# A change to a kernel

A Trainium2 kernel in raw Bass. Each change is traced through the code before it is run; then its result is given, and at the end why.

## The inputs

From the reference program:

~~~python
kernel_name = 'mk_prb_d1_jaxref_r4_0bb327'
_drawn_inputs = setup_inputs
def setup_inputs(seed: int=0):
    np.random.seed(seed)
    _w = jnp.asarray
    def _L0_attn_setup():
        import jax, jax.numpy as jnp
        import numpy as np
        H = 16
        SEG = 512
        DIL = 8
        BLOCK_M = 64
        key = jax.random.key(seed)
        k1, k2, k3 = jax.random.split(key, 3)
        B, M, D = (2, 2048, 256)
        x = jax.random.normal(k1, (B, M, D), dtype=jnp.float32)
        Wqkv = jax.random.normal(k2, (3 * D, D), dtype=jnp.float32) * 0.02
        Wout = jax.random.normal(k3, (D, D), dtype=jnp.float32) * 0.02
        return {'x': x, 'Wqkv': Wqkv, 'Wout': Wout}
    _L0_attn_in = _L0_attn_setup()
    def _L0_ffn_setup():
        import jax, jax.numpy as jnp
        import numpy as np
        HIDDEN = 256
        INTER = 1024
        key = jax.random.key(seed)
        k1, k2, k3, k4, k5 = jax.random.split(key, 5)
        hidden_states = jax.random.normal(k1, (4, 512, HIDDEN), dtype=jnp.float32)
        W1 = jax.random.normal(k2, (HIDDEN, INTER), dtype=jnp.float32) * (1.0 / np.sqrt(HIDDEN))
        b1 = jax.random.normal(k3, (INTER,), dtype=jnp.float32) * 0.02
        W2 = jax.random.normal(k4, (INTER, HIDDEN), dtype=jnp.float32) * (1.0 / np.sqrt(INTER))
        b2 = jax.random.normal(k5, (HIDDEN,), dtype=jnp.float32) * 0.02
        return {'hidden_states': hidden_states, 'W1': W1, 'b1': b1, 'W2': W2, 'b2': b2}
    _L0_ffn_in = _L0_ffn_setup()
    _d = {'L0_attn_x': _L0_attn_in['x'], 'L0_attn_Wqkv': _L0_attn_in['Wqkv'], 'L0_attn_Wout': _L0_attn_in['Wout'], 'L0_ffn_W1': _L0_ffn_in['W1'], 'L0_ffn_b1': _L0_ffn_in['b1'], 'L0_ffn_W2': _L0_ffn_in['W2'], 'L0_ffn_b2': _L0_ffn_in['b2']}
    _x0 = _d['L0_attn_x']
    _d['L0_attn_x'] = jax.random.normal(jax.random.fold_in(jax.random.key(seed), 1), (16, 1024, 256), dtype=_x0.dtype)
    del _x0
    return _d
def setup_inputs(seed=0):
    import zlib
    import numpy as np
    out = dict(_drawn_inputs(seed))
    spreads = {}
    factors = {'L0_attn_Wqkv': 5.357, 'L0_attn_Wout': 5.332, 'L0_ffn_b1': 4.93, 'L0_ffn_b2': 3.541}
    for name, (base, spread) in spreads.items():
        noise = np.random.default_rng([zlib.crc32(name.encode()), seed]).standard_normal(out[name].shape)
        drawn = base * np.exp(spread * noise) if base else spread * noise
        out[name] = jnp.asarray(drawn.astype(out[name].dtype))
    for name, factor in factors.items():
        out[name] = (out[name] * factor).astype(out[name].dtype)
    return out
~~~

## The kernel

This version passes the check below. Parts that the changes do not touch are left out, as marked.

~~~python
from contextlib import ExitStack
import concourse.bass as bass
from concourse import mybir
F32 = mybir.dt.float32
F32R = mybir.dt.float32r
ALU = mybir.AluOpType
ACT = mybir.ActivationFunctionType
AX = mybir.AxisListType
P = 128
H = 16
HD = 16
SEG = 512
DIL = 8
BLOCK_M = 64
KEYS = SEG // DIL
T = SEG // P
NB = SEG // BLOCK_M
PB = P // NB
PAIRS = H // 2
PW = 2 * HD
PR = 3 * PW
QUADS = 2
D = H * HD
DH = D // P
EPS = 1e-5
GUARD = 1e-10
def ln_attention_ffn(nc, x, wq_t, wkv_t, wout_t, w1, b1, w2, b2, out):
    NSEG = x.shape[0] * x.shape[1] // SEG
    INTER = w1.shape[1]
    NH = INTER // P
    SCALE = float(HD) ** -0.5
    HBUF = 4
    LAG = 2
    EARLY = 5
    YB = 2
    PAIR_ORDER = [half * (PAIRS // 2) + j for j in range(PAIRS // 2) for half in range(DH)]
    Q_PACKED = 16 * 3
    K_PACKED = 16 * 3
    assert D == 256 and x.shape[2] == D and NSEG % 2 == 0 and NH == PAIRS and 2 * KEYS == P
    assert T == 4 and PB * NB == P
    x_rows = x.rearrange("b (s p t) d -> (b s) p t d", p=P, t=T)
    x_key_rows = x.rearrange("b (k i) d -> (b k) i d", i=DIL)[:, 0]
    out_rows = out.rearrange("b (s p t) d -> (b s) p t d", p=P, t=T)
    with ExitStack() as ctx:
        def sb(name, shape, dt):
            return ctx.enter_context(nc.sbuf_tensor(name, shape, dt))
        def sem(name):
            return ctx.enter_context(nc.semaphore(name))
# ... lines 49 to 63 left out
        yt_dram = nc.dram_tensor("yt_dram", [P // PW, PW, P // PW, DH, T, PW], F32).ap()
# ... lines 65 to 70 left out
        xt_raw = sb("xt_raw", [P, DH, SEG], F32)
        xt_dram = nc.dram_tensor("xt_dram", [D // PW, PW, P // PW, P], F32).ap()
        xn_keys = sb("xn_keys", [P, D], F32)
        xt = [sb(f"xt_{n}", [P, 2, DH, SEG], F32R) for n in ("hi", "lo")]
        xkey = [sb(f"xkey_{n}", [P, DH, P], F32R) for n in ("hi", "lo")]
        q_part = [sb(f"q_{n}", [P, DH, SEG], F32R) for n in ("hi", "lo")]
        q_pack = sb("q_pack", [P, PAIRS, SEG], F32R)
        kv = sb("kv", [P, 2 * D], F32)
        v = sb("v", [P, 2, PAIRS, PW], F32)
        k_full = sb("k_full", [P, 2, DH, P], F32)
        k_part = [sb(f"k_{n}", [P, DH, P], F32R) for n in ("hi", "lo")]
        k_pack = sb("k_pack", [P, PAIRS // 2, DH, P], F32R)
        k_dram = nc.dram_tensor("k_dram", [2, PAIRS // 2, PW, DH * P], F32).ap()
        s_max = sb("s_max", [P, PAIRS, NB], F32)
        w_exp = sb("w_exp", [P, PAIRS, SEG], F32)
        num_den = sb("num_den", [P, QUADS, 2, SEG], F32)
        den = sb("den", [P, QUADS * D * SEG // (HD * QUADS * P)], F32)
        rden = sb("rden", [P, QUADS * D * SEG // (HD * QUADS * P)], F32)
        rden_rows = sb("rden_rows", [P, QUADS, SEG], F32)
        den_dram = nc.dram_tensor("den_dram", [P // PW, 2, QUADS, SEG], F32).ap()
        rden_dram = nc.dram_tensor("rden_dram", [P // PW, 2, QUADS, SEG], F32).ap()
        att = sb("att", [P, QUADS, SEG], F32)
        att_part = [sb(f"att_{n}", [P, QUADS, SEG], F32R) for n in ("hi", "lo")]
        h_full = sb("h_full", [P, HBUF, SEG], F32)
        h_part = [sb(f"h_{n}", [P, HBUF, SEG], F32R) for n in ("hi", "lo")]
        y_mem = sb("y_mem", [P, 2, T * D], F32)
        y_blocks = y_mem[:, 0].rearrange("p (i a t n) -> p i a t n", i=P // PW, a=DH, t=T)
        y_back = y_mem[:, 1].rearrange("p (j a t n) -> p j a t n", j=P // PW, a=DH, t=T)
        w1_raw = w_exp[:].rearrange("p a b -> p (a b)")[:, 0:DH * INTER].rearrange("p (c n) -> p c n", c=DH)
        w2_raw = w_exp[:].rearrange("p a b -> p (a b)")[:, DH * INTER:].rearrange("p (c n) -> p c n", c=NH)
        wkv_raw = y_mem[:].rearrange("p a b -> p (a b)")[:, 0:2 * DH * D].rearrange("p (c n) -> p c n", c=DH)
        wq_raw = y_mem[:].rearrange("p a b -> p (a b)")[:, 2 * DH * D:3 * DH * D].rearrange("p (c n) -> p c n", c=DH)
        wout_raw = y_mem[:].rearrange("p a b -> p (a b)")[:, 3 * DH * D:].rearrange("p (c n) -> p c n", c=DH)
        def bank(name):
            return ctx.enter_context(nc.psum_tensor(name, [P, SEG], F32))
        misc_banks = ctx.enter_context(nc.psum_tensor("misc", [P, 2, SEG], F32))
        misc = [misc_banks[:, i] for i in range(2)]
        h_bank = [bank(f"h_bank{i}") for i in range(2)]
        s_banks = ctx.enter_context(nc.psum_tensor("s_banks", [P, 2, SEG], F32))
        s_bank = [s_banks[:, i] for i in range(2)]
        pv_banks = [misc_banks, s_banks]
        y_bank = [bank(f"y_bank{i}") for i in range(YB)]
        def key_banks(s):
            return (s_bank[0], s_bank[1]) if isinstance(s, int) and s == -2 else (misc[1], misc[0])
        const_loaded = sem("const_loaded")
        wkv_loaded = sem("wkv_loaded")
        wq_loaded = sem("wq_loaded")
        w1_loaded = sem("w1_loaded")
        w2_loaded = sem("w2_loaded")
        wout_loaded = sem("wout_loaded")
        identity_zero = sem("identity_zero")
        consts_made = sem("consts_made")
        masks_zero = sem("masks_zero")
        masks_made = sem("masks_made")
        k_mask_psum = sem("k_mask_psum")
        wkv_hi = sem("wkv_hi")
        wkv_lo = sem("wkv_lo")
        wq_hi = sem("wq_hi")
        wq_lo = sem("wq_lo")
        w1_hi = [sem(f"w1_hi{i}") for i in range(2)]
        w1_lo = [sem(f"w1_lo{i}") for i in range(2)]
        w2_hi = [sem(f"w2_hi{i}") for i in range(2)]
        w2_lo = [sem(f"w2_lo{i}") for i in range(2)]
        wout_hi = sem("wout_hi")
        wout_lo = sem("wout_lo")
        xn_part = sem("xn_part")
        x_loaded = [sem(f"x_loaded{i}") for i in range(2)]
        x_keys_loaded = sem("x_keys_loaded")
        x_again = [sem(f"x_again{i}") for i in range(2)]
        x_b2_ready = sem("x_b2_ready")
        stats_part = sem("stats_part")
        stats_ready = sem("stats_ready")
        var_ready = sem("var_ready")
        rstd_ready = sem("rstd_ready")
        xn_ready = sem("xn_ready")
        xn_keys_ready = sem("xn_keys_ready")
        z_ready = sem("z_ready")
        xt_out = sem("xt_out")
        xt_in = sem("xt_in")
        xkey_psum = sem("xkey_psum")
        xkey_hi = sem("xkey_hi")
        xkey_lo = sem("xkey_lo")
        kv_psum = sem("kv_psum")
        kv_ready = sem("kv_ready")
        kt_psum = sem("kt_psum")
        k_ready = sem("k_ready")
        xt_psum = sem("xt_psum")
        xt_hi = sem("xt_hi")
        xt_lo = sem("xt_lo")
        q_psum = sem("q_psum")
        q_hi = sem("q_hi")
        q_lo = sem("q_lo")
        pair_packed = [sem(f"pair_packed{j}") for j in range(PAIRS // 2)]
        k_out = sem("k_out")
        k_packed = sem("k_packed")
        v_ready = sem("v_ready")
        k_hi = sem("k_hi")
        k_lo = sem("k_lo")
        s_psum = sem("s_psum")
        max_ready = sem("max_ready")
        s_shifted = sem("s_shifted")
        w_ready = sem("w_ready")
        pv_psum = sem("pv_psum")
        num_den_ready = sem("num_den_ready")
        den_out = sem("den_out")
        den_in = sem("den_in")
        den_guarded = sem("den_guarded")
        num_merged = sem("num_merged")
        rden_out = sem("rden_out")
        rden_rows_in = sem("rden_rows_in")
        rden_ready = sem("rden_ready")
        att_ready = sem("att_ready")
        att_hi = sem("att_hi")
        att_lo = sem("att_lo")
        h_psum = sem("h_psum")
        h_ready = sem("h_ready")
        h_hi = sem("h_hi")
        h_lo = sem("h_lo")
        h_used = sem("h_used")
        y_psum = sem("y_psum")
        y_ready = sem("y_ready")
        y_out = sem("y_out")
        y_in = sem("y_in")
        y_added = sem("y_added")
        y_stored = [sem(f"y_stored{i}") for i in range(2)]
        def pair_order(s):
            return range(PAIRS) if isinstance(s, int) and s == -1 else PAIR_ORDER
        def score_bank(s, n):
            if isinstance(s, int) and s == -1 and n in (2, 3):
                return misc[n % 2]
            return s_bank[n % 2]
        def query_banks(s):
            return y_bank if isinstance(s, int) and s == -2 else h_bank
        def past(count):
            return max(count, 0) if isinstance(count, int) else count
        def iterations(eng, first_step, lead_step, step):
            def fixed(s):
                step(s, s % 2, s >= 0, 0 <= s + 1 < NSEG, s + 2 < NSEG, s + 3 < NSEG)
            first_step()
            lead_step()
            for s in range(2):
                fixed(s)
            with eng.Fori(1, NSEG // 2 - 2) as half:
                step(half * 2, 0, True, True, True, True)
                step(half * 2 + 1, 1, True, True, True, True)
            for s in range(NSEG - 4, NSEG):
                fixed(s)
        def tiles(par):
            return T + 1 - par
        def tile_steps(s, ffn):
            if isinstance(s, int) and s == -1:
                return {i: i for i in range(LAG, EARLY)}, {i: i - LAG for i in range(LAG, EARLY)}
            if isinstance(s, int) and s == 0:
                return {LAG + 2 + i: EARLY + LAG + i for i in range(NH - EARLY - LAG)}, \
                       {LAG + 2 + i: EARLY - LAG + i for i in range(NH - EARLY)}
            if not ffn:
                return {}, {}
            return {i: i for i in range(LAG, NH)}, {i: i - LAG for i in range(LAG, NH)}
        def tail_tiles(s, attention):
            if isinstance(s, int) and s < 0:
                return 0, [(0, 1), (EARLY, EARLY + 1)][s + 2]
            return s + 1, (0, 1) if attention else ()
        def w1_half(tile, half):
            return tile[:, :, half * (INTER // 2):(half + 1) * (INTER // 2)]
        def w2_half(tile, half):
            return tile[:, half * (NH // 2):(half + 1) * (NH // 2)]
        def f32(tile):
            return tile.bitcast(F32)
        def by_tensor(s):
            return isinstance(s, int) and s <= 0
        def later(s):
            return not (isinstance(s, int) and s == 0)
        def by_rows(s):
            return isinstance(s, int) and s == NSEG - 1
        def block_order(tile):
            return tile.rearrange("p (i t n) -> p t i n", i=P // PW, t=T)
        def token_order(tile):
            return tile.rearrange("p (t i n) -> p t i n", i=P // PW, t=T)
        block = ctx.enter_context(nc.Block())
        @block.sync
        def _(sp):
            def load_x(seg, par):
                sp.dma_start(x_raw[:, par], x_rows[seg]).then_inc(x_loaded[par], 16)
            def load_keys(seg):
                sp.dma_start(x_keys[:], x_key_rows[bass.ds(seg * KEYS, P)]).then_inc(x_keys_loaded, 16)
            def first_step():
                load_keys(0)
                load_x(0, 0)
                sp.dma_start(wkv_raw, wkv_t.rearrange("(c p) n -> p c n", p=P)).then_inc(wkv_loaded, 16)
                sp.dma_start(wq_raw, wq_t.rearrange("(c p) n -> p c n", p=P)).then_inc(wq_loaded, 16)
                sp.dma_start(w1_raw, w1.rearrange("(c p) n -> p c n", p=P)).then_inc(w1_loaded, 16)
# ... lines 262 to 269 left out
            def keys_to_dram(s):
                sp.wait_ge(k_hi, s + 3)
                sp.dma_start(k_dram[0].rearrange("j d n -> (j d) n"),
                             f32(k_part[0][:]).rearrange("p c n -> p (c n)")).then_inc(k_out, 16)
                sp.wait_ge(k_lo, s + 3)
                sp.dma_start(k_dram[1].rearrange("j d n -> (j d) n"),
                             f32(k_part[1][:]).rearrange("p c n -> p (c n)")).then_inc(k_out, 16)
            def pack_keys(s):
                sp.wait_ge(k_out, (s + 2) * 32)
                for r, part in enumerate((0, 0, 1)):
                    sp.dma_start(f32(k_pack[PW * r:PW * (r + 1)]).rearrange("d j c n -> d j (c n)"),
                                 k_dram[part].rearrange("j d n -> d j n")).then_inc(k_packed, 16)
            def pack(s, j):
                if j == 0:
                    sp.wait_ge(q_hi, (s + 3) * DH)
                    sp.wait_ge(q_lo, (s + 3) * DH)
                for r, part in enumerate((0, 1, 0)):
                    sp.dma_start(f32(q_pack[PW * r:PW * (r + 1), j::PAIRS // 2, :]),
                                 f32(q_part[part][PW * j:PW * (j + 1)])).then_inc(pair_packed[j], 16)
            def den_to_dram(s):
                sp.wait_ge(num_den_ready, (s + 1) * QUADS)
                for a in range(2):
                    sp.dma_start(den_dram[:, a], num_den[1 - a::PW, :, a]).then_inc(den_out, 16)
            def den_spread(s):
                sp.wait_ge(den_out, (s + 1) * 32)
                sp.dma_start(den[:], den_dram.rearrange("j a q (c n) -> (j a q c) n", c=P // H)).then_inc(den_in, 16)
                sp.dma_start(num_den[1::2, :, 0], num_den[1::2, :, 1]).then_inc(num_merged, 16)
            def rden_to_dram(s):
                sp.wait_ge(rden_ready, s + 1)
                sp.dma_start(rden_dram.rearrange("j a q (c n) -> (j a q c) n", c=P // H), rden[:]).then_inc(rden_out, 16)
            def rden_spread(s):
                sp.wait_ge(rden_out, (s + 1) * 16)
                for j in range(P // PW):
                    sp.dma_start(rden_rows[PW * j:PW * (j + 1)].rearrange("p q n -> p (q n)"),
                                 rden_dram[j].rearrange("a q n -> a (q n)").unsqueeze(0).to_broadcast([HD, 2, QUADS * SEG])
                                 ).then_inc(rden_rows_in, 16)
            def lead_step():
                sp.wait_ge(xn_ready, 1)
                load_x(2, 0)
                sp.wait_ge(xn_keys_ready, 2)
                load_keys(2)
                keys_to_dram(-1)
                pack_keys(-1)
                pack(-1, 0)
                den_to_dram(0)
                pack(-1, 1)
                den_spread(0)
                pack(-1, 2)
                pack(-1, 3)
            def blocks_to_dram(s):
                sp.wait_ge(z_ready, s)
                for i in range(P // PW):
                    sp.dma_start(xt_dram[:, :, i].rearrange("j c n -> c j n"),
                                 z[PW * i:PW * (i + 1)].rearrange("c j t n -> c j (t n)")).then_inc(xt_out, 16)
            def transposed_in(s):
                sp.wait_ge(xt_out, s * 64)
                sp.dma_start(xt_raw[:], xt_dram.rearrange("(a j) c i n -> (j c) a (i n)", a=DH)).then_inc(xt_in, 16)
            def load_again(s, par):
                sp.wait_ge(y_stored[par], (s - par) * 8)
                sp.dma_start(x_b2[:, par], x_rows[s]).then_inc(x_again[par], 16)
            def y_to_dram(s):
                sp.wait_ge(y_ready, (s + 1) * YB)
                for j in range(P // PW):
                    sp.dma_start(yt_dram[:, :, j].rearrange("i n a t c -> n i (a t c)"),
                                 y_blocks[PW * j:PW * (j + 1)].rearrange("n i a t c -> n i (a t c)")).then_inc(y_out, 16)
            def y_from_dram(s):
                sp.wait_ge(y_out, (s + 1) * 64)
                sp.dma_start(y_mem[:, 1], yt_dram.rearrange("i n j a t c -> (i n) (j a t c)")).then_inc(y_in, 16)
            def store(s, par):
                sp.wait_ge(y_added, (s + 1) * DH)
                sp.dma_start(out_rows[s], x_b2[:, par]).then_inc(y_stored[par], 16)
            def step(s, par, ffn, attention, norm, load):
                if norm and not by_tensor(s):
                    blocks_to_dram(s)
                if ffn:
                    rden_to_dram(s)
                if norm and not by_tensor(s):
                    transposed_in(s)
                if isinstance(s, int) and s == 0:
                    rden_spread(s)
                if load:
                    sp.wait_ge(xn_ready, s + 2)
                    load_x(s + 3, 1 - par)
                if load and par == 1:
                    sp.wait_ge(xn_keys_ready, s + 3)
                    load_keys(s + 3)
                if ffn and not (isinstance(s, int) and s == 0):
                    rden_spread(s)
                if ffn and later(s):
                    y_to_dram(s - 1)
                if ffn:
                    load_again(s, par)
                if ffn and later(s):
                    y_from_dram(s - 1)
                if norm:
                    keys_to_dram(s)
                    pack(s, 0)
                    pack_keys(s)
                    pack(s, 1)
                if attention:
                    den_to_dram(s + 1)
                if norm:
                    pack(s, 2)
                if attention:
                    den_spread(s + 1)
                if norm:
                    pack(s, 3)
                if ffn and later(s):
                    store(s - 1, 1 - par)
                if ffn and by_rows(s):
                    for b in range(YB):
                        sp.wait_ge(y_ready, s * YB + b + 1)
                        sp.dma_start(out_rows[s][:, 2 * b:2 * b + 2], x_b2[:, par, 2 * b:2 * b + 2]).then_inc(y_stored[par], 16)
            iterations(sp, first_step, lead_step, step)
            sp.wait_ge(y_stored[0], 16 * (NSEG // 2))
            sp.wait_ge(y_stored[1], 16 * (NSEG // 2 + 1))
        @block.gpsimd
        def _(pool):
            pool.memset(minus_half[:], -0.5).then_inc(consts_made, 1)
            pool.memset(eps[:], EPS).then_inc(consts_made, 1)
            pool.memset(identity[:], 0.0).then_inc(identity_zero, 1)
            pool.wait_ge(identity_zero, 1)
            pool.affine_select(out=identity[:], in_=identity[:], compare_op=ALU.not_equal, fill=1.0,
                               base=0, pattern=[[-1, P]], channel_multiplier=1).then_inc(consts_made, 1)
            def inverse_deviation(s, par):
                pool.wait_ge(stats_ready, s + 1)
                pool.wait_ge(xn_ready, past(s))
                pool.wait_ge(consts_made, 3)
                w = tiles(par)
                pool.tensor_tensor(var_eps[:, 0:w], mean_var[:, 0:w, 1], eps[:, 0:w], ALU.add).then_inc(var_ready, 1)
                pool.wait_ge(var_ready, s + 1)
                pool.tensor_tensor(rstd[:, 0:w], var_eps[:, 0:w], minus_half[:, 0:w],
                                   ALU.pow).then_inc(rstd_ready, 1)
            def hidden_lo(s, i):
                n = s * NH + i
                pool.wait_ge(h_ready, n + 1)
                pool.wait_ge(h_hi, n + 1)
                pool.wait_ge(h_used, past(n - HBUF + 1))
                pool.tensor_tensor(h_part[1][:, i % HBUF], h_full[:, i % HBUF], f32(h_part[0][:, i % HBUF]),
                                   ALU.subtract).then_inc(h_lo, 1)
            def attention_out(s, quad):
                pool.wait_ge(rden_rows_in, (s + 1) * 64)
                pool.wait_ge(num_merged, (s + 1) * 16)
                pool.wait_ge(att_hi, past((s - 1) * QUADS + quad + 1))
                pool.tensor_tensor(att[:, quad], num_den[:, quad, 0], rden_rows[:, quad], ALU.mult).then_inc(att_ready, 1)
            def attention_lo(s, quad, par):
                pool.wait_ge(att_ready, s * QUADS + quad + 1)
                pool.wait_ge(att_hi, s * QUADS + quad + 1)
                pool.tensor_tensor(att_part[1][:, quad], att[:, quad], f32(att_part[0][:, quad]),
                                   ALU.subtract).then_inc(att_lo, 1)
            def residual(s, par):
                if isinstance(s, int) and s == 0:
                    pool.wait_ge(const_loaded, 32)
                pool.wait_ge(x_again[par], (s - par) * 8 + 16)
                pool.tensor_tensor(x_b2[:, par], x_b2[:, par],
                                   b2_rows[:].unsqueeze(1).to_broadcast([P, T, D]), ALU.add).then_inc(x_b2_ready, 1)
            def step(s, par, ffn, attention, norm, load):
                first, _ = tile_steps(s, ffn)
                for i in range(LAG, NH):
                    if i in first:
                        hidden_lo(past(s), first[i])
                    if i == 2 and ffn and later(s):
                        residual(s - 1, 1 - par)
                    if i == 5 and by_rows(s):
                        residual(s, par)
                if attention and ffn:
                    for quad in range(QUADS):
                        attention_out(s, quad)
                    for quad in range(QUADS):
                        attention_lo(s, quad, par)
                segment, tail = tail_tiles(s, attention)
                for i in tail:
                    hidden_lo(segment, i)
                if load:
                    inverse_deviation(s + 3, 1 - par)
            def first_step():
                inverse_deviation(0, 0)
                for half in range(2):
                    pool.wait_ge(w1_hi[half], 1)
                    pool.tensor_tensor(w1_half(w1s[1], half), w1_half(w1_raw, half), f32(w1_half(w1s[0], half)),
                                       ALU.subtract).then_inc(w1_lo[half], 1)
                pool.wait_ge(w2_hi[0], 1)
                pool.wait_ge(k_lo, 1)
                pool.tensor_tensor(w2_half(w2s[1], 0), w2_half(w2_raw, 0), f32(w2_half(w2s[0], 0)),
                                   ALU.subtract).then_inc(w2_lo[0], 1)
                inverse_deviation(1, 1)
            def lead_step():
                pool.wait_ge(xn_ready, 2)
                for i in range(4):
                    hidden_lo(0, i)
                hidden_lo(0, 4)
                inverse_deviation(2, 0)
                hidden_lo(0, EARLY)
                hidden_lo(0, EARLY + 1)
            iterations(pool, first_step, lead_step, step)
        @block.scalar
        def _(act):
            def weight_hi(raw, hi, loaded, count, done):
                act.wait_ge(loaded, count)
                act.copy(hi, raw).then_inc(done, 1)
            def hidden(s, i):
                n = s * NH + i
                if isinstance(n, int) and n == 0:
                    act.wait_ge(const_loaded, 32)
                act.wait_ge(h_psum, n + 1)
                act.wait_ge(h_lo, past(n - HBUF + 1))
                act.wait_ge(h_used, past(n - HBUF + 1))
                act.activation(h_part[0][:, i % HBUF], h_bank[i % 2][:], ACT.Relu,
                               bias=b1_cols[:, i:i + 1]).then_inc(h_hi, 1)
                act.activation(h_full[:, i % HBUF], h_bank[i % 2][:], ACT.Relu,
                               bias=b1_cols[:, i:i + 1]).then_inc(h_ready, 1)
            def exponential(s, n):
                pair = pair_order(s)[n]
                act.wait_ge(s_shifted, (s + 1) * PAIRS + n + 1)
                act.activation(w_exp[:, pair], w_exp[:, pair], ACT.Exp).then_inc(w_ready, 1)
            def attention_hi(s, quad, par):
                act.wait_ge(att_ready, s * QUADS + quad + 1)
                act.wait_ge(y_psum, past(s * YB))
                act.copy(att_part[0][:, quad], att[:, quad]).then_inc(att_hi, 1)
            def attention_drain(s, quad):
                n = (s + 1) * QUADS + quad + 1
                act.wait_ge(pv_psum, n)
                act.wait_ge(att_ready, past(n - QUADS))
                act.copy(num_den[:, quad], pv_banks[quad][:]).then_inc(num_den_ready, 1)
            def keys_hi(s):
                act.wait_ge(xkey_psum, s + 4)
                act.wait_ge(kv_psum, past(s + 2))
                act.copy(xkey[0][:].rearrange("p c k -> p (c k)"),
                         key_banks(s)[0][:, 0:DH * P]).then_inc(xkey_hi, 2)
            def transposed_hi(s, par):
                act.wait_ge(h_psum, past((s + 1) * NH))
                if not by_tensor(s):
                    act.wait_ge(xt_in, s * 16)
                for c in range(DH):
                    if by_tensor(s):
                        act.wait_ge(xt_psum, (s + 2) * DH + c + 1)
                        act.copy(xt[0][:, par, c], misc[c][:]).then_inc(xt_hi, 1)
                    else:
                        act.copy(token_order(xt[0][:, par, c]), block_order(xt_raw[:, c])).then_inc(xt_hi, 1)
            def queries_hi(s, m):
                act.wait_ge(q_psum, (s + 2) * DH + m + 1)
                act.copy(q_part[0][:, m], query_banks(s)[m][:]).then_inc(q_hi, 1)
            def pair_keys_hi(s, par):
                act.wait_ge(k_ready, s + 3)
                act.copy(k_part[0][:], k_full[:, par]).then_inc(k_hi, 1)
            def first_step():
                weight_hi(wkv_raw, wkv[0][:], wkv_loaded, 16, wkv_hi)
                weight_hi(wq_raw, wq[0][:], wq_loaded, 16, wq_hi)
                keys_hi(-2)
                weight_hi(w1_half(w1_raw, 0), w1_half(w1s[0], 0), w1_loaded, 16, w1_hi[0])
                transposed_hi(-2, 0)
                weight_hi(w1_half(w1_raw, 1), w1_half(w1s[0], 1), w1_loaded, 16, w1_hi[1])
                weight_hi(w2_half(w2_raw, 0), w2_half(w2s[0], 0), w2_loaded, 16, w2_hi[0])
                queries_hi(-2, 0)
                pair_keys_hi(-2, 0)
                queries_hi(-2, 1)
                weight_hi(w2_half(w2_raw, 1), w2_half(w2s[0], 1), w2_loaded, 16, w2_hi[1])
            def lead_step():
# ... lines 528 to 537 left out
                exponential(-1, 5)
                act.wait_ge(s_psum, PAIRS)
                pair_keys_hi(-1, 1)
                hidden(0, 4)
# ... lines 542 to 550 left out
            def step(s, par, ffn, attention, norm, load):
# ... lines 552 to 566 left out
                if attention:
                    exponential(s, PAIRS - 3)
                if attention:
                    exponential(s, PAIRS - 2)
                if norm:
                    pair_keys_hi(s, par)
                if attention:
                    exponential(s, PAIRS - 1)
                if norm:
                    for m in range(DH):
# ... lines 577 to 589 left out
        def _(dve):
            def weight_lo(raw, hi, lo, hi_made, done):
                dve.wait_ge(hi_made, 1)
                dve.tensor_tensor(lo[:], raw, f32(hi[:]), ALU.subtract).then_inc(done, 1)
# ... lines 594 to 600 left out
            dve.wait_ge(k_mask_psum, 1)
            dve.tensor_copy(k_mask[:], s_bank[1][:, 0:P]).then_inc(masks_made, 1)
            def statistics(s, par):
                dve.wait_ge(x_loaded[par], (s - par) * 8 + 16)
                for t in range(T):
                    op = dve.bn_stats(stats[:, t], x_raw[:, par, t])
                if par == 0:
                    dve.wait_ge(x_keys_loaded, s * 8 + 16)
                    op = dve.bn_stats(stats[:, T], x_keys[:])
                op.then_inc(stats_part, 1)
            def mean_variance(s, par):
                for t in range(tiles(par)):
                    op = dve.bn_aggr(mean_var[:, t], stats[:, t])
                op.then_inc(stats_ready, 1)
            def statistics_done(s):
                dve.wait_ge(stats_part, s + 1)
                dve.wait_ge(var_ready, past(s))
            def normalise_keys(s):
                dve.wait_ge(stats_ready, s + 1)
                dve.wait_ge(rstd_ready, s + 1)
                dve.wait_ge(xkey_psum, past(s))
                dve.tensor_scalar(xn_keys[:], x_keys[:], mean_var[:, T, 0:1], rstd[:, T:T + 1],
                                  ALU.subtract, ALU.mult).then_inc(xn_keys_ready, 2)
            def keys_lo(s):
                dve.wait_ge(xkey_hi, s + 4)
                dve.tensor_tensor(xkey[1][:].rearrange("p c k -> p (c k)"), key_banks(s)[0][:, 0:DH * P],
                                  f32(xkey[0][:]).rearrange("p c k -> p (c k)"),
                                  ALU.subtract).then_inc(xkey_lo, 2)
            def drain_kv(s):
                dve.wait_ge(kv_psum, s + 4)
                dve.tensor_copy(kv[:], key_banks(s)[1][:]).then_inc(kv_ready, 2)
            def mask_k(s):
                dve.wait_ge(kt_psum, s + 4)
                kt = key_banks(s)[0][:, 0:DH * P].rearrange("p (c s k) -> p c s k", c=DH, s=2)
                for seg in range(2):
                    dve.tensor_tensor(k_full[:, seg].rearrange("p c (a k) -> p c a k", a=2),
                                      kt[:, :, seg].unsqueeze(2).to_broadcast([P, DH, 2, KEYS]),
                                      k_mask[:].rearrange("p (a k) -> p a k", a=2).unsqueeze(1).to_broadcast(
                                          [P, DH, 2, KEYS]), ALU.mult).then_inc(k_ready, 1)
            def normalise(s, par):
                dve.wait_ge(stats_ready, s + 1)
                dve.wait_ge(rstd_ready, s + 1)
                if isinstance(s, int) and s <= 3:
                    dve.wait_ge(xt_psum, s * DH)
                else:
                    dve.wait_ge(z_ready, s - 3)
                for t in range(T):
                    op = dve.tensor_scalar(xn[:, t], x_raw[:, par, t], mean_var[:, t, 0:1], rstd[:, t:t + 1],
                                           ALU.subtract, ALU.mult)
                    if isinstance(s, int) and s == 0 and t < T - 1:
                        op.then_inc(xn_part, 1)
                op.then_inc(xn_ready, 1)
            def transpose_blocks(s):
                dve.wait_ge(xn_ready, s + 3)
                dve.transpose(z[:].rearrange("p j t n -> p t j n"),
                              xn[:].rearrange("p t (j n) -> p t j n", n=PW)).then_inc(z_ready, 1)
            def shift_scores(s, n):
                pair = pair_order(s)[n]
                ps = score_bank(s, n).rearrange("p (t n i) -> p t n i", t=T, n=NB)
                dve.wait_ge(s_psum, (s + 1) * PAIRS + n + 1)
                dve.tensor_reduce(s_max[:, pair], ps.rearrange("p t n i -> p n t i"), AX.XY,
                                  ALU.max).then_inc(max_ready, 1)
                if n == 0:
                    dve.wait_ge(pv_psum, past((s + 1) * QUADS))
                dve.wait_ge(max_ready, (s + 1) * PAIRS + n + 1)
                top = s_max[:, pair].unsqueeze(1).unsqueeze(3).to_broadcast([P, T, NB, PB])
                dve.tensor_tensor(w_exp[:, pair].rearrange("p (t n i) -> p t n i", t=T, n=NB), ps, top,
                                  ALU.subtract).then_inc(s_shifted, 1)
            def invert_den(s):
                dve.wait_ge(den_in, (s + 1) * 16)
                dve.tensor_scalar(den[:], den[:], GUARD, None, ALU.add).then_inc(den_guarded, 1)
                dve.wait_ge(den_guarded, s + 1)
                dve.wait_ge(rden_out, past(s * 16))
                dve.reciprocal(rden[:], den[:]).then_inc(rden_ready, 1)
# ... lines 675 to 687 left out
            def transposed_lo(s, par):
                for c in range(DH):
                    dve.wait_ge(xt_hi, (s + 2) * DH + c + 1)
                    if by_tensor(s):
                        dve.tensor_tensor(xt[1][:, par, c], misc[c][:], f32(xt[0][:, par, c]),
                                          ALU.subtract).then_inc(xt_lo, 1)
                    else:
                        dve.tensor_tensor(token_order(xt[1][:, par, c]), block_order(xt_raw[:, c]),
                                          token_order(f32(xt[0][:, par, c])), ALU.subtract).then_inc(xt_lo, 1)
            def keys_projected_lo(s, par):
                dve.wait_ge(k_hi, s + 3)
                dve.tensor_tensor(k_part[1][:], k_full[:, par], f32(k_part[0][:]), ALU.subtract).then_inc(k_lo, 1)
            def queries_lo(s, m):
                dve.wait_ge(q_hi, (s + 2) * DH + m + 1)
                dve.tensor_tensor(q_part[1][:, m], query_banks(s)[m][:], f32(q_part[0][:, m]),
                                  ALU.subtract).then_inc(q_lo, 1)
            def pair_values(s, par):
                dve.wait_ge(kv_ready, s + 3)
                dve.wait_ge(pv_psum, past((s + 1) * QUADS))
                for a in range(2):
                    dve.tensor_copy(
                        v[a * KEYS:(a + 1) * KEYS, par].rearrange("p n (d a) -> p n d a", a=2)[:, :, :, a],
                        kv[par * KEYS:(par + 1) * KEYS, D:].rearrange("p (n a d) -> p n a d", a=2, d=HD)[:, :, a, :]
                    ).then_inc(v_ready, 1)
            def add_residual(s, par):
                dve.wait_ge(x_b2_ready, s + 1)
                dve.wait_ge(y_in, (s + 1) * 16)
                for a in range(DH):
                    rows = x_b2[:, par, :, a * P:(a + 1) * P].rearrange("p t (j c) -> p t j c", c=PW)
                    dve.tensor_tensor(rows, y_back[:, :, a].rearrange("p j t c -> p t j c"), rows,
                                      ALU.add).then_inc(y_added, 1)
            def step(s, par, ffn, attention, norm, load):
                keys = norm and par == 0
                for n in range(PAIRS):
                    if n == 0 and keys:
                        normalise_keys(s + 2)
# ... lines 724 to 780 left out
                queries_lo(-2, 0)
                keys_projected_lo(-2, 0)
                mean_variance(1, 1)
                queries_lo(-2, 1)
            def lead_step():
                for n in range(PAIRS):
                    if n == 0:
                        dve.wait_ge(w1_lo[0], 1)
                        dve.wait_ge(w1_lo[1], 1)
                    if n == 2:
                        normalise(1, 1)
                    if n == 4:
                        dve.wait_ge(w2_lo[0], 1)
                    if n == 6:
                        weight_lo(w2_half(w2_raw, 1), w2_half(w2s[0], 1), w2_half(w2s[1], 1), w2_hi[1], w2_lo[1])
                        transposed_lo(-1, 1)
                        keys_projected_lo(-1, 1)
                        pair_values(-2, 0)
                    shift_scores(-1, n)
                for m in range(DH):
                    queries_lo(-1, m)
                statistics(2, 0)
                statistics_done(2)
                mean_variance(2, 0)
                pair_values(-1, 1)
                weight_lo(wout_raw, wout[0], wout[1], wout_hi, wout_lo)
            iterations(dve, first_step, lead_step, step)
        @block.tensor
        def _(pe):
            def three_products(ps, pairs, start, stop, alone=True):
                for c, (stationary, moving) in enumerate(pairs):
                    for n, (a, b) in enumerate(((0, 0), (0, 1), (1, 0))):
                        mm = pe.matmul(ps, stationary[a], moving[b], start=start and c == 0 and n == 0,
                                       stop=stop and c == len(pairs) - 1 and n == 2, skip_group_check=not alone)
                return mm
            def first_product(s, i, par, attention=True):
                n = s * NH + i
                if isinstance(s, int) and s == 0 and i % (NH // 2) == 0:
                    pe.wait_ge(w1_lo[i // (NH // 2)], 1)
                if isinstance(n, int) and n in (EARLY, EARLY + 1):
                    pe.wait_ge(q_lo, 2 * DH)
                elif i < 2 and attention:
                    pe.wait_ge(q_lo, (s + 1) * DH + i + 1)
                elif i >= 2:
                    pe.wait_ge(h_ready, n - 1)
                three_products(h_bank[i % 2][:],
                               [([w[:, c, i * P:(i + 1) * P] for w in w1s], [x_[:, par, c] for x_ in xt])
                                for c in range(DH)], True, True).then_inc(h_psum, 1)
            def second_product(s, i, parts=(0, 1)):
                n = s * NH + i
                if isinstance(s, int) and s == 0 and i % (NH // 2) == 0:
                    pe.wait_ge(w2_lo[i // (NH // 2)], 1)
                if isinstance(s, int) and s == 0 and i == 0:
                    pe.wait_ge(q_lo, DH)
                if 0 in parts:
                    pe.wait_ge(h_hi, n + 1)
                    pe.wait_ge(h_lo, n + 1)
                for b in parts:
                    if i == 0:
                        pe.wait_ge(y_ready, past((s - 1) * YB + b + 1))
                    if by_rows(s):
                        for t in range(2 * b, 2 * b + 2):
                            mm = three_products(y_bank[b][:, (t % 2) * D:(t % 2 + 1) * D],
                                                [([h[:, i % HBUF, t * P:(t + 1) * P] for h in h_part],
                                                  [w[:, i, :] for w in w2s])], i == 0 and t % 2 == 0, False, alone=False)
                    else:
                        mm = three_products(y_bank[b][:], [([w[:, i, b * P:(b + 1) * P] for w in w2s],
                                                            [h[:, i % HBUF] for h in h_part])], i == 0, False, alone=False)
                if DH - 1 in parts:
                    mm.then_inc(h_used, 1)
            def output_product(s, par):
                pe.wait_ge(att_hi, (s + 1) * QUADS)
                pe.wait_ge(att_lo, (s + 1) * QUADS)
                if isinstance(s, int) and s == 0:
                    pe.wait_ge(wout_lo, 1)
                for b in range(YB):
                    if by_rows(s):
                        for t in range(2 * b, 2 * b + 2):
                            mm = three_products(y_bank[b][:, (t % 2) * D:(t % 2 + 1) * D],
                                                [([a[:, m, t * P:(t + 1) * P] for a in att_part],
                                                  [w[:, m, :] for w in wout]) for m in range(DH)],
                                                False, t % 2 == 1, alone=False)
                    else:
                        mm = three_products(y_bank[b][:], [([w[:, m, b * P:(b + 1) * P] for w in wout],
                                                            [a[:, m] for a in att_part]) for m in range(DH)],
                                            False, True, alone=False)
                    mm.then_inc(y_psum, 1)
            def scores(s, n):
                pair = PAIR_ORDER[n]
                if n % 2 == 0:
                    pe.wait_ge(pair_packed[n // 2], (s + 1) * Q_PACKED)
                if n == 0:
                    pe.wait_ge(num_den_ready, past((s + 1) * QUADS))
                    pe.wait_ge(k_packed, (s + 1) * K_PACKED)
                pe.wait_ge(s_shifted, past((s + 1) * PAIRS + n - 1))
                pe.matmul(s_bank[n % 2], k_pack[0:PR, pair % (PAIRS // 2), pair // (PAIRS // 2)], q_pack[0:PR, pair], start=True,
                          stop=True).then_inc(s_psum, 1)
            def first_scores(group, queries_made, shifted):
                pe.wait_ge(k_lo, 1)
                pe.wait_ge(q_lo, queries_made)
                pe.wait_ge(s_shifted, shifted)
                for n, (a, b) in enumerate(((0, 0), (0, 1), (1, 0))):
                    for pair in group:
                        half, j = divmod(pair, PAIRS // DH)
                        mm = pe.matmul(score_bank(-1, pair), k_part[a][PW * j:PW * (j + 1), half],
                                       q_part[b][PW * j:PW * (j + 1), half], start=n == 0, stop=n == 2)
                        if n == 2:
                            mm.then_inc(s_psum, 1)
            def transpose_x(s, par):
                if isinstance(s, int) and s == -2:
                    for t in range(T):
                        if t < T - 1:
                            pe.wait_ge(xn_part, t + 1)
                        else:
                            pe.wait_ge(xn_ready, 1)
                        for c in range(DH):
                            mm = pe.transpose(misc[c][:, t * P:(t + 1) * P], xn[:, t, c * P:(c + 1) * P], identity[:])
                            if t == T - 1:
                                mm.then_inc(xt_psum, 1)
                    return
                pe.wait_ge(xn_ready, s + 3)
                pe.wait_ge(num_den_ready, past((s + 1) * QUADS))
                if par == 0 and not (isinstance(s, int) and s == -2):
                    pe.wait_ge(kv_ready, s + 4)
                    pe.wait_ge(k_ready, s + 4)
                for c in range(DH):
                    for t in range(T):
                        mm = pe.transpose(misc[c][:, t * P:(t + 1) * P], xn[:, t, c * P:(c + 1) * P], identity[:])
                    mm.then_inc(xt_psum, 1)
            def transpose_keys(s):
                pe.wait_ge(xn_keys_ready, s + 4)
                pe.wait_ge(num_den_ready, past((s + 1) * QUADS))
                for c in range(DH):
                    mm = pe.transpose(key_banks(s)[0][:, c * P:(c + 1) * P], xn_keys[:, c * P:(c + 1) * P], identity[:])
                mm.then_inc(xkey_psum, 2)
            def keys_values(s):
                if isinstance(s, int) and s == -2:
                    pe.wait_ge(wkv_lo, 1)
                pe.wait_ge(xkey_hi, s + 4)
                pe.wait_ge(xkey_lo, s + 4)
                pe.wait_ge(num_den_ready, past((s + 1) * QUADS))
                three_products(key_banks(s)[1][:], [([k[:, c] for k in xkey], [w[:, c] for w in wkv]) for c in range(DH)],
                               True, True).then_inc(kv_psum, 2)
            def transpose_k(s):
                pe.wait_ge(kv_ready, s + 4)
                for m in range(DH):
                    mm = pe.transpose(key_banks(s)[0][:, m * P:(m + 1) * P], kv[:, m * P:(m + 1) * P], identity[:])
                mm.then_inc(kt_psum, 2)
            def queries(s, par, m):
                if isinstance(s, int) and s == -2:
                    pe.wait_ge(wq_lo, 1)
                pe.wait_ge(xt_hi, (s + 3) * DH)
                pe.wait_ge(xt_lo, (s + 3) * DH)
                if isinstance(s, int) and s == -1:
                    pe.wait_ge(h_ready, EARLY)
                elif not (isinstance(s, int) and s == -2):
                    pe.wait_ge(h_ready, past(s * NH + NH - 1 + m))
                three_products(query_banks(s)[m][:], [([w[:, c, m * P:(m + 1) * P] for w in wq],
                                               [x_[:, par, c] for x_ in xt]) for c in range(DH)],
                               True, True).then_inc(q_psum, 1)
            def weighted_values_waits(s, par, norm):
                pe.wait_ge(v_ready, (s + 2) * 2)
                pe.wait_ge(w_ready, (s + 2) * PAIRS)
                if norm and by_tensor(s):
                    pe.wait_ge(xt_lo, (s + 3) * DH)
                elif norm and par == 0:
                    pe.wait_ge(k_ready, s + 4)
            def weighted_values(s, quad, par):
                for j in range(PAIRS // QUADS):
                    pair = quad * (PAIRS // QUADS) + j
                    for a in range(2):
                        rows = slice(a * KEYS, (a + 1) * KEYS)
                        mm = pe.matmul(pv_banks[quad][PW * j:PW * (j + 1), a], v[rows, 1 - par, pair], w_exp[rows, pair],
                                       start=True, stop=True)
                mm.then_inc(pv_psum, 1)
            def step(s, par, ffn, attention, norm, load):
                first, second = tile_steps(s, ffn)
                if attention:
                    scores(s, 0)
                    scores(s, 1)
                for i in range(LAG, NH):
                    if i == 3 and norm and par == 0:
                        transpose_keys(s)
                    if i == 5 and norm and par == 0:
                        keys_values(s)
                    if i == 6 and norm and par == 0:
                        transpose_k(s)
                    if i == NH - 1 and norm and by_tensor(s):
                        transpose_x(s, par)
                    if i in first:
                        first_product(past(s), first[i], par if ffn else 1 - par)
# ... lines 972 to 994 left out
                if ffn:
                    output_product(s, par)
            pe.wait_ge(consts_made, 3)
            pe.wait_ge(masks_made, 2)
            pe.transpose(s_bank[1][:, 0:P], k_mask_t[:], identity[:]).then_inc(k_mask_psum, 1)
            def first_step():
                transpose_keys(-2)
                transpose_x(-2, 0)
                keys_values(-2)
                queries(-2, 0, 0)
                transpose_k(-2)
                queries(-2, 0, 1)
            def lead_step():
# ... lines 1008 to 1020 left out
                for m in range(DH):
                    queries(-1, 1, m)
                weighted_values_waits(-1, 1, True)
                weighted_values(-1, 0, 1)
                weighted_values(-1, 1, 1)
# ... lines 1026 to 1028 left out
def kernel(L0_attn_x, L0_attn_Wqkv, L0_attn_Wout, L0_ffn_W1, L0_ffn_b1, L0_ffn_W2, L0_ffn_b2):
# ... lines 1030 to 1045 left out
    args = [nc.dram_tensor(name, a.shape, mybir.dt.from_np(a.dtype), kind="ExternalInput").ap()
            for name, a in arrays.items()]
    out = nc.dram_tensor("out", arrays["x"].shape, F32, kind="ExternalOutput").ap()
# ... lines 1049 to 1052 left out
~~~

## The check

Each version is built for the chip and then run in the instruction-level simulator with its race detector on. The run must end, and the outputs must be finite and agree with the reference within bounds. A version can fail by a data race, a semaphore race, a deadlock, NaN or inf, wrong values, a read of memory that it has not written, or a refusal by the build. The simulator fills memory that was never written with NaN and refuses most reads of bytes that still belong to an earlier tile.

## Change 1, to the kernel above

~~~diff
--- before.py
+++ after.py
@@ -163,6 +163,7 @@
         pair_packed = [sem(f"pair_packed{j}") for j in range(PAIRS // 2)]
         k_out = sem("k_out")
         k_packed = sem("k_packed")
+        pack_zeroed = sem("pack_zeroed")
         v_ready = sem("v_ready")
         k_hi = sem("k_hi")
         k_lo = sem("k_lo")
@@ -391,6 +392,11 @@
             pool.wait_ge(identity_zero, 1)
             pool.affine_select(out=identity[:], in_=identity[:], compare_op=ALU.not_equal, fill=1.0,
                                base=0, pattern=[[-1, P]], channel_multiplier=1).then_inc(consts_made, 1)
+            pool.wait_ge(consts_made, 3)
+            pool.memset(f32(k_pack[PR:P]).rearrange("p j c n -> p (j c n)"), 0.0).then_inc(pack_zeroed, 1)
+            pool.wait_ge(pack_zeroed, 1)
+            pool.memset(f32(q_pack[PR:P]).rearrange("p n t -> p (n t)"), 0.0).then_inc(pack_zeroed, 1)
+            pool.wait_ge(pack_zeroed, 2)
             def inverse_deviation(s, par):
                 pool.wait_ge(stats_ready, s + 1)
                 pool.wait_ge(xn_ready, past(s))
@@ -873,7 +879,9 @@
                     pe.wait_ge(num_den_ready, past((s + 1) * QUADS))
                     pe.wait_ge(k_packed, (s + 1) * K_PACKED)
                 pe.wait_ge(s_shifted, past((s + 1) * PAIRS + n - 1))
-                pe.matmul(s_bank[n % 2], k_pack[0:PR, pair % (PAIRS // 2), pair // (PAIRS // 2)], q_pack[0:PR, pair], start=True,
+                if isinstance(s, int) and s == 0 and n == 0:
+                    pe.wait_ge(pack_zeroed, 2)
+                pe.matmul(s_bank[n % 2], k_pack[:, pair % (PAIRS // 2), pair // (PAIRS // 2)], q_pack[:, pair], start=True,
                           stop=True).then_inc(s_psum, 1)
             def first_scores(group, queries_made, shifted):
                 pe.wait_ge(k_lo, 1)
~~~

### Trace

1. The hunks in order. Hunk 1 adds one semaphore, `pack_zeroed`. Hunk 2 adds, on the gpsimd queue before `first_step`, a wait on `consts_made`, two memsets (`k_pack[PR:P]` and `q_pack[PR:P]`, bitcast to F32) and waits on `pack_zeroed`. Hunk 3 adds a PE wait on `pack_zeroed` at s == 0, n == 0, and widens both operands of the `scores` matmul from `0:PR` to all 128 partitions; output `s_bank[n % 2]` is unchanged.

2. Hunk 1, the name. The printed list holds roughly a hundred semaphores, and the Trainium skill's overview gives 256 per NeuronCore. One more does not exhaust them. No SBUF or PSUM is allocated, so no space sum arises.

3. Hunk 2, legality. PW = 2·16 = 32 and PR = 3·32 = 96, so `PR:P` is partitions 96..127: 32 partitions starting on a quadrant boundary. `k_pack` is [128, 4, 2, 128], and the slice flattens to [32, 1024]. `q_pack` is [128, 8, 512], flattening to [32, 4096]. Both are SBUF, so the GpSimd ban on PSUM is not touched. The views use `f32(slice).rearrange(...)`, the form already built in `f32(k_pack[PW * r:PW * (r + 1)]).rearrange("d j c n -> d j (c n)")`. Dims j, c, n are contiguous, so grouping is valid. The partition stays in dim 0.

4. Hunk 2, counts. `consts_made` receives 1 from `minus_half`, 1 from `eps` and 1 from the `affine_select`: 3, all issued earlier on this queue, so `pool.wait_ge(consts_made, 3)` ends. The first memset takes `pack_zeroed` to 1. Only after `wait_ge(pack_zeroed, 1)` is the second issued, taking it to 2, then the wait for 2 ends. Can different increments meet the wait for 1? The second increment is issued behind that wait, so only the first can meet it. The wait for 2 needs both.

5. Can the gpsimd prelude now hang the others? Its waits depend only on gpsimd instructions, with no DMA, DVE or PE input. PE's opening `pe.wait_ge(consts_made, 3)` is met by increments before the new block. `inverse_deviation(0, 0)` merely starts later. No cycle is formed.

6. Do the memsets overlap another writer? `pack_keys` loops r over 0, 1, 2 and writes rows 0..31, 32..63 and 64..95. `pack` writes the same three row ranges of `q_pack`. Neither reaches row 96, so the DMAs at s = -1, in the loop, or at the last norm step share no bytes with the zeroing and cannot undo it. The raw weight views alias `w_exp` and `y_mem`, not these two tensors. Some declarations before them are left out and are not guessed at.

7. Hunk 3, the first read. Where is `scores` first called? The printed `step` has `scores(s, 0)` and `scores(s, 1)` under `if attention`; `iterations` runs `fixed(0)` first, with attention true because NSEG = 16·1024/512 = 32. The s = -1 scores go through `first_scores`, which reads `k_part` and `q_part`. Parts of PE's `lead_step` and `step` are left out; the printed code has s = 0 as the first packed segment, since `pair_packed` must reach (0 + 1)·48.

8. At s = 0, n = 0 the new `pe.wait_ge(pack_zeroed, 2)` stands directly before the matmul. Both memsets have completed by then, the increments being attached to the memsets themselves. For n = 1..7 and every later s, including register-valued s where `isinstance` is false, the matmuls follow on the same PE queue behind that wait. Nothing writes rows 96..127 again, so no further wait is owed.

9. Is the wider matmul legal and right? Stationary `k_pack[:, j, half]` is [128, 128], moving `q_pack[:, pair]` is [128, 512], both F32R from partition 0, and 512 fp32 output columns fill one bank. Contraction rows 0..95 give the former three products; rows 96..127 add 0·0 each. Without zeroing of both operands a NaN could enter, but each has its own memset. The F32R bytes were already produced through F32 bitcasts by DMA, and the zeros too are written through F32 bitcasts, by memset.

10. Other PE neighbours: `num_den_ready`, `k_packed`, `pair_packed` and `s_shifted` waits all remain, so the `s_bank` reuse and the packing order are as before. No wait was removed anywhere.

11. Weighing: the riskiest new access is the PE read of `q_pack[96:128]` at s = 0, and `pe.wait_ge(pack_zeroed, 2)` closes it for data and ordering alike. No fault was found on the printed lines; the forecast is that the version passes.

Verdict before the run: it passes the check (chance of passing: 94 in 100).

### Result

The version passed the check. It also gave the right result on a Trainium2 chip.

## Why change 1 passed

A near version failed with a data race:

~~~text
RaceCondition: Serialization hazard (Pool instruction with Q7 core 6 writing SBUF partitions 96-111 then Pool instruction with Q7 core 0 writing SBUF partitions 96-111): the earlier instruction is Pool instruction #9 and engine Pool is only synchronized with Pool instructions through #7 when the current instruction issues; two Q7 cores both reading, or both writing, the same 16 SBUF partitions at the same time can corrupt data and hang the Pool engine (seen on trn2 hardware). Make the Pool engine wait for the earlier instruction's completion before it issues the current one.
Earlier instruction:
[cut]
~~~

From that version to this one:

~~~diff
--- before.py
+++ after.py
@@ -393,6 +393,9 @@
             pool.affine_select(out=identity[:], in_=identity[:], compare_op=ALU.not_equal, fill=1.0,
                                base=0, pattern=[[-1, P]], channel_multiplier=1).then_inc(consts_made, 1)
+            pool.wait_ge(consts_made, 3)
             pool.memset(f32(k_pack[PR:P]).rearrange("p j c n -> p (j c n)"), 0.0).then_inc(pack_zeroed, 1)
+            pool.wait_ge(pack_zeroed, 1)
             pool.memset(f32(q_pack[PR:P]).rearrange("p n t -> p (n t)"), 0.0).then_inc(pack_zeroed, 1)
+            pool.wait_ge(pack_zeroed, 2)
             def inverse_deviation(s, par):
                 pool.wait_ge(stats_ready, s + 1)
~~~

The easiest place to break was the Pool queue, where the new memsets start at partition 96 while their neighbours start at 0. By the settled rule, Q7 cores count from the operand's start partition: in `affine_select(out=identity[:], ...)` core 6 writes partitions 96-111, but in the memset of `k_pack[PR:P]` core 0 does.

The message supplies the deciding rule: two cores writing the same 16 partitions at once can corrupt data and hang the engine, so Pool must wait for the earlier completion. The Trainium skill's GPSIMD page agrees that consecutive Pool instructions are no barrier between cores.

The near version lacked all three added waits. Its message, core 6 then core 0 on 96-111, fits `affine_select` followed by the first memset; that pair is likely, since the printed part does not name it. `pool.wait_ge(consts_made, 3)` closes it, because the third increment is attached to `affine_select`.

`pool.wait_ge(pack_zeroed, 2)` closes the reverse pair: the `q_pack` memset, then the `tensor_tensor` in `inverse_deviation`, which appears to start at 0 (its buffer declarations are left out). A version without only that wait: not run. Both memsets start at 96 and share one core map, so the middle wait is not needed against this two-core hazard.

The trace in hindsight. The forecast was right. Steps 4, 5 and 8 carry the pass: the counts 3, 1 and 2 can be met, and PE waits for both memsets.

The trace missed the Pool core hazard. Step 4 tested the three added waits only for hangs and mixed increments, and step 11 named the PE read as riskiest, whereas the near run broke between Pool instructions. Steps 3 and 4 had the start partition 96 and the waits in hand without joining them.

Step 7 leaned in part on left-out PE lines, and said so. The simulator pass settles zeroed rows 96 to 127 and the wider matmul there; the chip run, reported right, supports both.

To carry over. When adding Pool instructions whose operand starts at a partition other than 0, map Q7 cores from each operand's start and check that a completion wait separates them from Pool neighbours touching the same partitions through other cores.
